# Layer 0 of the relational convolution: three of the four bases by the 15-product scheme instead of two, with weight loads, sum buffers, PSUM banks and share counting rescheduled

A Trainium2 kernel in Tile, reviewed for correctness before it was run.

## The reference

~~~python
import numpy as np
import jax
import jax.numpy as jnp
def _softmax(x, axis=-1):
    return jax.nn.softmax(x, axis=axis)
def _gelu(x):
    return jax.nn.gelu(x, approximate=True)
def _silu(x):
    return jax.nn.silu(x)
def _sigmoid(x):
    return jax.nn.sigmoid(x)
def _layernorm(x, axis=-1, eps=1e-05):
    m = jnp.mean(x, axis=axis, keepdims=True)
    v = jnp.var(x, axis=axis, keepdims=True)
    return (x - m) / jnp.sqrt(v + eps)
def _scatter_add(tgt, idx, src, axis=0):
    return tgt.at[idx].add(src)
def _segment_sum(src, seg, n):
    return jax.ops.segment_sum(src, seg, n)
kernel_name = 'mk_gnn_preln_d2_gnn_r8_a5563a'
def setup_inputs(seed: int=0):
    np.random.seed(seed)
    _w = jnp.asarray
    def _rec_inputs():
        import jax
        import jax.numpy as jnp
        _gk = jax.random.key(seed)
        x = -0.0005963 + 1.001 * jax.random.normal(jax.random.fold_in(_gk, 1), (384, 1024), jnp.float32)
        _s = jax.random.randint(jax.random.fold_in(_gk, 2), (6144,), 0, 384, jnp.int32)
        _d = jax.random.randint(jax.random.fold_in(_gk, 3), (6144,), 0, 384, jnp.int32)
        _loop = jnp.arange(384, dtype=jnp.int32)
        src = jnp.concatenate([_s, _d, _loop])
        dst = jnp.concatenate([_d, _s, _loop])
        _o = jnp.argsort(dst, stable=True)
        src = src[_o]
        dst = dst[_o]
        edge_type_5 = jax.random.randint(jax.random.fold_in(_gk, 12), (12672,), 0, 5, jnp.int32)
        edge_type_6 = jax.random.randint(jax.random.fold_in(_gk, 13), (12672,), 0, 6, jnp.int32)
        return (x, src, dst, edge_type_5, edge_type_6)
    x, src, dst, edge_type_5, edge_type_6 = _rec_inputs()
    def _L0_gnn_setup():
        import jax, jax.numpy as jnp
        import numpy as np
        N = 384
        E = 12288
        IN_F = 1024
        OUT_F = 1024
        H = 16
        D = OUT_F // H
        NUM_ETYPES = 4
        def _build_mask(edge_index, edge_type, edge_type_weights, dtype):
            src, dst = (edge_index[0], edge_index[1])
            w = jax.nn.softplus(edge_type_weights)
            mask = jnp.full((N, N), -jnp.inf, dtype=dtype)
            mask = mask.at[src, dst].set(w[edge_type - 1])
            diag = jnp.diagonal(mask)
            idx = jnp.arange(N)
            mask = mask.at[idx, idx].set(jnp.where(jnp.isneginf(diag), w[3], diag))
            return mask
        key = jax.random.key(seed)
        ks = jax.random.split(key, 20)
        p = lambda k, shape: jax.random.normal(k, shape, dtype=jnp.float32) * 0.02
        return {'x': jax.random.normal(ks[0], (N, IN_F), dtype=jnp.float32), 'edge_index': jax.random.randint(ks[1], (2, E), 0, N), 'edge_type': jax.random.randint(ks[2], (E,), 1, NUM_ETYPES + 1), 'edge_type_weights': jnp.ones((NUM_ETYPES,), jnp.float32) + 0.1 * jax.random.normal(ks[3], (NUM_ETYPES,), dtype=jnp.float32), 'wq': p(ks[4], (OUT_F, IN_F)), 'bq': p(ks[5], (OUT_F,)), 'wk': p(ks[6], (OUT_F, IN_F)), 'bk': p(ks[7], (OUT_F,)), 'wv': p(ks[8], (OUT_F, IN_F)), 'bv': p(ks[9], (OUT_F,)), 'wiq': p(ks[10], (OUT_F, OUT_F)), 'biq': p(ks[11], (OUT_F,)), 'wik': p(ks[12], (OUT_F, OUT_F)), 'bik': p(ks[13], (OUT_F,)), 'wiv': p(ks[14], (OUT_F, OUT_F)), 'biv': p(ks[15], (OUT_F,)), 'wo': p(ks[16], (OUT_F, OUT_F)), 'bo': p(ks[17], (OUT_F,))}
    _L0_gnn_all = _L0_gnn_setup()
    _L0_gnn_in = {k: v for k, v in _L0_gnn_all.items() if k in ('edge_type_weights', 'wq', 'bq', 'wk', 'bk', 'wv', 'bv', 'wiq', 'biq', 'wik', 'bik', 'wiv', 'biv', 'wo', 'bo')}
    del _L0_gnn_all
    def _L1_gnn_setup():
        import jax, jax.numpy as jnp
        import numpy as np
        N = 2048
        E = 32768
        HID = 1024
        D = 768
        R = 6
        B = 4
        L = 2
        BN_EPS = 1e-05
        LN_EPS = 1e-05
        def _rgcn_conv(x, src, dst, edge_type, basis, comp, root, bias):
            n = x.shape[0]
            W = jnp.einsum('rb,bio->rio', comp, basis)
            h_all = jnp.einsum('ni,rio->rno', x, W)
            counts = jnp.zeros((R, n), x.dtype).at[edge_type, dst].add(1.0)
            norm = 1.0 / counts[edge_type, dst]
            msg = h_all[edge_type, src] * norm[:, None]
            agg = jax.ops.segment_sum(msg, dst, num_segments=n)
            return agg + x @ root + bias
        def _batchnorm(x, gamma, beta):
            mean = jnp.mean(x, axis=0)
            var = jnp.var(x, axis=0)
            return gamma * (x - mean) * jax.lax.rsqrt(var + BN_EPS) + beta
        def _layernorm(x, gamma, beta):
            mean = jnp.mean(x, axis=-1, keepdims=True)
            var = jnp.var(x, axis=-1, keepdims=True)
            return gamma * (x - mean) * jax.lax.rsqrt(var + LN_EPS) + beta
        key = jax.random.key(seed)
        ks = jax.random.split(key, 16)
        s = 0.02
        return {'h_text': jax.random.normal(ks[0], (N, HID), jnp.float32), 'edge_index': jax.random.randint(ks[1], (2, E), 0, N, jnp.int32), 'edge_type': jax.random.randint(ks[2], (E,), 0, R, jnp.int32), 'w_in': jax.random.normal(ks[3], (HID, D), jnp.float32) * s, 'b_in': jnp.zeros((D,), jnp.float32), 'basis': jax.random.normal(ks[4], (L, B, D, D), jnp.float32) * s, 'comp': jax.random.normal(ks[5], (L, R, B), jnp.float32), 'root': jax.random.normal(ks[6], (L, D, D), jnp.float32) * s, 'conv_bias': jnp.zeros((L, D), jnp.float32), 'bn_gamma': jnp.ones((L, D), jnp.float32), 'bn_beta': jnp.zeros((L, D), jnp.float32), 'w_out': jax.random.normal(ks[7], (D, HID), jnp.float32) * s, 'b_out': jnp.zeros((HID,), jnp.float32), 'ln_gamma': jnp.ones((HID,), jnp.float32), 'ln_beta': jnp.zeros((HID,), jnp.float32)}
    _L1_gnn_all = _L1_gnn_setup()
    _L1_gnn_in = {k: v for k, v in _L1_gnn_all.items() if k in ('w_in', 'b_in', 'basis', 'comp', 'root', 'conv_bias', 'bn_gamma', 'bn_beta', 'w_out', 'b_out', 'ln_gamma', 'ln_beta')}
    del _L1_gnn_all
    return {'x': x, 'src': src, 'dst': dst, 'edge_type_5': edge_type_5, 'edge_type_6': edge_type_6, 'L0_gnn_edge_type_weights': _L0_gnn_in['edge_type_weights'], 'L0_gnn_wq': _L0_gnn_in['wq'], 'L0_gnn_bq': _L0_gnn_in['bq'], 'L0_gnn_wk': _L0_gnn_in['wk'], 'L0_gnn_bk': _L0_gnn_in['bk'], 'L0_gnn_wv': _L0_gnn_in['wv'], 'L0_gnn_bv': _L0_gnn_in['bv'], 'L0_gnn_wiq': _L0_gnn_in['wiq'], 'L0_gnn_biq': _L0_gnn_in['biq'], 'L0_gnn_wik': _L0_gnn_in['wik'], 'L0_gnn_bik': _L0_gnn_in['bik'], 'L0_gnn_wiv': _L0_gnn_in['wiv'], 'L0_gnn_biv': _L0_gnn_in['biv'], 'L0_gnn_wo': _L0_gnn_in['wo'], 'L0_gnn_bo': _L0_gnn_in['bo'], 'L1_gnn_w_in': _L1_gnn_in['w_in'], 'L1_gnn_b_in': _L1_gnn_in['b_in'], 'L1_gnn_basis': _L1_gnn_in['basis'], 'L1_gnn_comp': _L1_gnn_in['comp'], 'L1_gnn_root': _L1_gnn_in['root'], 'L1_gnn_conv_bias': _L1_gnn_in['conv_bias'], 'L1_gnn_bn_gamma': _L1_gnn_in['bn_gamma'], 'L1_gnn_bn_beta': _L1_gnn_in['bn_beta'], 'L1_gnn_w_out': _L1_gnn_in['w_out'], 'L1_gnn_b_out': _L1_gnn_in['b_out'], 'L1_gnn_ln_gamma': _L1_gnn_in['ln_gamma'], 'L1_gnn_ln_beta': _L1_gnn_in['ln_beta']}
def reference(x, src, dst, edge_type_5, edge_type_6, L0_gnn_edge_type_weights, L0_gnn_wq, L0_gnn_bq, L0_gnn_wk, L0_gnn_bk, L0_gnn_wv, L0_gnn_bv, L0_gnn_wiq, L0_gnn_biq, L0_gnn_wik, L0_gnn_bik, L0_gnn_wiv, L0_gnn_biv, L0_gnn_wo, L0_gnn_bo, L1_gnn_w_in, L1_gnn_b_in, L1_gnn_basis, L1_gnn_comp, L1_gnn_root, L1_gnn_conv_bias, L1_gnn_bn_gamma, L1_gnn_bn_beta, L1_gnn_w_out, L1_gnn_b_out, L1_gnn_ln_gamma, L1_gnn_ln_beta):
    import jax
    import jax.numpy as jnp
    def _L0_gnn_ref(x, edge_index, edge_type, edge_type_weights, wq, bq, wk, bk, wv, bv, wiq, biq, wik, bik, wiv, biv, wo, bo):
        import jax, jax.numpy as jnp
        import numpy as np
        N = 384
        E = 12288
        IN_F = 1024
        OUT_F = 1024
        H = 16
        D = OUT_F // H
        NUM_ETYPES = 4
        def _build_mask(edge_index, edge_type, edge_type_weights, dtype):
            src, dst = (edge_index[0], edge_index[1])
            w = jax.nn.softplus(edge_type_weights)
            mask = jnp.full((N, N), -jnp.inf, dtype=dtype)
            mask = mask.at[src, dst].set(w[edge_type - 1])
            diag = jnp.diagonal(mask)
            idx = jnp.arange(N)
            mask = mask.at[idx, idx].set(jnp.where(jnp.isneginf(diag), w[3], diag))
            return mask
        q = x @ wq.T + bq
        k = x @ wk.T + bk
        v = x @ wv.T + bv
        q2 = (q @ wiq.T + biq).reshape(N, H, D).transpose(1, 0, 2)
        k2 = (k @ wik.T + bik).reshape(N, H, D).transpose(1, 0, 2)
        v2 = (v @ wiv.T + biv).reshape(N, H, D).transpose(1, 0, 2)
        mask = _build_mask(edge_index, edge_type, edge_type_weights, x.dtype)
        scale = 1.0 / np.sqrt(D).astype(np.float32)
        scores = jnp.einsum('hnd,hmd->hnm', q2, k2) * scale + mask[None]
        attn = jax.nn.softmax(scores, axis=-1)
        out = jnp.einsum('hnm,hmd->hnd', attn, v2)
        out = out.transpose(1, 0, 2).reshape(N, OUT_F)
        return out @ wo.T + bo
    def _L1_gnn_ref(h_text, edge_index, edge_type, w_in, b_in, basis, comp, root, conv_bias, bn_gamma, bn_beta, w_out, b_out, ln_gamma, ln_beta):
        import jax, jax.numpy as jnp
        import numpy as np
        N = 2048
        E = 32768
        HID = 1024
        D = 768
        R = 6
        B = 4
        L = 2
        BN_EPS = 1e-05
        LN_EPS = 1e-05
        def _rgcn_conv(x, src, dst, edge_type, basis, comp, root, bias):
            n = x.shape[0]
            W = jnp.einsum('rb,bio->rio', comp, basis)
            h_all = jnp.einsum('ni,rio->rno', x, W)
            counts = jnp.zeros((R, n), x.dtype).at[edge_type, dst].add(1.0)
            norm = 1.0 / counts[edge_type, dst]
            msg = h_all[edge_type, src] * norm[:, None]
            agg = jax.ops.segment_sum(msg, dst, num_segments=n)
            return agg + x @ root + bias
        def _batchnorm(x, gamma, beta):
            mean = jnp.mean(x, axis=0)
            var = jnp.var(x, axis=0)
            return gamma * (x - mean) * jax.lax.rsqrt(var + BN_EPS) + beta
        def _layernorm(x, gamma, beta):
            mean = jnp.mean(x, axis=-1, keepdims=True)
            var = jnp.var(x, axis=-1, keepdims=True)
            return gamma * (x - mean) * jax.lax.rsqrt(var + LN_EPS) + beta
        src, dst = (edge_index[0], edge_index[1])
        x = jax.nn.relu(h_text @ w_in + b_in)
        for l in range(L):
            h_in = x
            x = _rgcn_conv(x, src, dst, edge_type, basis[l], comp[l], root[l], conv_bias[l])
            x = jax.nn.relu(x)
            x = x + h_in
            x = _batchnorm(x, bn_gamma[l], bn_beta[l])
        h_final = x @ w_out + b_out
        return _layernorm(h_final, ln_gamma, ln_beta)
    edge_index = jnp.stack([src, dst])
    h = jnp.maximum(_layernorm(x, axis=-1), 0.0)
    x = x + _L0_gnn_ref(h, edge_index, edge_type_5, L0_gnn_edge_type_weights, L0_gnn_wq, L0_gnn_bq, L0_gnn_wk, L0_gnn_bk, L0_gnn_wv, L0_gnn_bv, L0_gnn_wiq, L0_gnn_biq, L0_gnn_wik, L0_gnn_bik, L0_gnn_wiv, L0_gnn_biv, L0_gnn_wo, L0_gnn_bo)
    h = jnp.maximum(_layernorm(x, axis=-1), 0.0)
    x = x + _L1_gnn_ref(h, edge_index, edge_type_6, L1_gnn_w_in, L1_gnn_b_in, L1_gnn_basis, L1_gnn_comp, L1_gnn_root, L1_gnn_conv_bias, L1_gnn_bn_gamma, L1_gnn_bn_beta, L1_gnn_w_out, L1_gnn_b_out, L1_gnn_ln_gamma, L1_gnn_ln_beta)
    return x
~~~

## The kernel before

This version passed the check below.

Parts that the change does not touch are left out, as marked.

~~~python
import math
from contextlib import ExitStack
import numpy as np
import concourse.bass as bass
import concourse.tile as tile
from concourse import mybir
from concourse._compat import with_exitstack
F32 = mybir.dt.float32
F16 = mybir.dt.float16
BF16 = mybir.dt.bfloat16
I32 = mybir.dt.int32
AF = mybir.ActivationFunctionType
ALU = mybir.AluOpType
P = 128
N = 384
NT = N // P
E = 12672
EC = E // P
D = 1024
KD = D // P
H = 16
HD = D // H
DC = 768
KC = DC // P
HC = DC // 2
HC2 = DC // 3
HN = N // 2
R = 6
B = 4
L = 2
EPS = 1e-5
NEG = -1e30
MT = 4
PER = 27
PAD = MT * PER
DEALT = range(7, 21)
PIECES = (0, 1, 3, 6, 9, 12, 15, 18, 21, 24, PER)
MCELLS, ACELLS = N * N, N * R * N
X_SUMS = (
# ... lines 40 to 51 left out
W_SUMS = (
# ... lines 53 to 63 left out
PRODUCTS = (
# ... lines 65 to 72 left out
    (12, 12, 3, ((3, -1),)),
    (13, 13, 0, ((2, 1),)),
    (8, 11, 3, ((0, 1), (6, -1))),
    (14, 0, 1, ((0, 1), (2, 1))),
    (15, 14, 0, ((0, 1), (3, -1))),
    (0, 15, 3, ((1, -1),)),
    (16, 3, 0, ((6, -1),)),
)
NPROD = len(PRODUCTS)
BY_15 = 2
BQ, BK, BV, BIQ, BIK, BIV, B_IN, CB, GAM, BET, NCOL = 0, 8, 16, 24, 32, 40, 48, 54, 66, 78, 90
R_BO, R_BOUT, R_LNG, R_LNB = range(4)
@with_exitstack
def gnn_kernel(ctx: ExitStack, tc: tile.TileContext, out, x, edges, chunks, cols, rows, small,
               wq, wk, wv, wiq, wik, wiv, wo, w_in, basis, thirds, root, root_thirds, w_out):
    nc = tc.nc
    PSUM = bass.MemoryType.PSUM
    ctx.enter_context(tc.manual_schedule(engines={mybir.EngineType.PE, mybir.EngineType.Pool, mybir.EngineType.SP,
                                                  mybir.EngineType.DVE}))
    const = ctx.enter_context(tc.tile_pool(name="const", bufs=1))
    wpool = ctx.enter_context(tc.tile_pool(name="wpool", bufs=5))
    keep = ctx.enter_context(tc.tile_pool(name="keep", bufs=1))
    tiny = ctx.enter_context(tc.tile_pool(name="tiny", bufs=4))
    tables = ctx.enter_context(tc.tile_pool(name="tables", bufs=1, space=bass.MemoryType.DRAM))
    psum = ctx.enter_context(tc.tile_pool(name="psum", bufs=1, space=PSUM))
    ring = list(range(8))
    def bank(i, name):
        return psum.tile([P, 512], F32, tag=f"bank{i}", name=name)
    def next_bank(name, among=range(8)):
# ... lines 102 to 104 left out
        return bank(i, name)
    def load_rows(dst, src, whole=False):
        if len(src.shape) == 3 and src.shape[1] == P:
            n, _, size = src.shape
            flat = dst.rearrange("p k o -> p (k o)")
# ... lines 110 to 115 left out
    def wload(src, shape, name, whole=False):
        w = wpool.tile([P, *shape], F32, tag="w", name=name)
        load_rows(w, src, whole)
        return w
    turn = [0]
    def evacuate(dst, src, bias=None, relu=False):
        turn[0] ^= 1
        if turn[0]:
            if relu:
                nc.scalar.activation(dst, src, AF.Relu, bias=0.0 if bias is None else bias)
            elif bias is not None:
                nc.scalar.activation(dst, src, AF.Identity, bias=bias)
            else:
                nc.scalar.copy(dst, src)
        elif relu:
            if bias is None:
                nc.vector.tensor_scalar(dst, src, 0.0, None, ALU.max)
            else:
                nc.vector.tensor_scalar(dst, src, bias, 0.0, ALU.add, ALU.max)
        elif bias is not None:
            nc.vector.tensor_scalar(dst, src, bias, None, ALU.add)
        else:
            nc.vector.tensor_copy(dst, src)
    x_sb = keep.tile([P, NT, D], F32, name="x_sb")
# ... lines 140 to 142 left out
    nat = const.tile([EC, 3, P], I32, name="nat")
    nc.sync.dma_start(nat, chunks)
    nc.sync.dma_start(x_sb[:, NT - 1, :], x[(NT - 1) * P:, :])
    cell_n = const.tile([EC, P], F32, name="cell_n")
    keys_n = const.tile([EC, P], I32, name="keys_n")
    cols_sb = const.tile([P, NCOL], F32, name="cols_sb")
    nc.scalar.dma_start(cols_sb, cols)
    small_sb = const.tile([P, 52], F32, name="small_sb")
    jp = const.tile([P, P], I32, name="jp")
    nc.gpsimd.iota(jp, pattern=[[1, P]], base=0, channel_multiplier=-1)
    ident = const.tile([P, P], F32, name="ident")
    nc.vector.tensor_scalar(ident, jp, 0.0, None, ALU.is_equal)
    ones = const.tile([P, P], F32, name="ones")
    nc.gpsimd.memset(ones, 1.0)
    minus = const.tile([P, 1], F32, name="minus")
    nc.gpsimd.memset(minus, -1.0)
    eps = const.tile([P, 1], F32, name="eps")
    nc.vector.memset(eps, EPS)
    root_eps = const.tile([P, 1], F32, name="root_eps")
    nc.scalar.activation(root_eps, eps, AF.Sqrt)
    hT = keep.tile([P, KD, N], F32, tag="hT", name="hT")
# ... lines 164 to 166 left out
    mask8 = keep.tile([P, NT, N], F32, tag="mask8", name="mask8")
    def row_sums(src, n=2):
        st = tiny.tile([P, 4, 6], F32, tag="st", name="st")[:, :n, :]
# ... lines 170 to 172 left out
    def row_spread(st):
        mv = tiny.tile([P, 2], F32, tag="mv", name="mv")
        nc.vector.bn_aggr(mv, st.rearrange("p a b -> p (a b)"))
        sd = tiny.tile([P, 1], F32, tag="sd", name="sd")
# ... lines 177 to 193 left out
    mtab = [tables.tile([MCELLS + P, 1], F32, name=f"mtab{i}") for i in range(MT)]
    atab = [tables.tile([ACELLS + P, 1], F32, name=f"atab{i}") for i in range(2)]
    keys_d = tables.tile([PAD, P], I32, name="keys_d")
    def edge_steps(ep, none, zero):
        edges_i = ep.tile([P, 4, EC], I32, name="edges_i")
# ... lines 199 to 206 left out
        own = ep.tile([P, 2, PAD], F32, name="own")
        sr = ep.tile([P, EC], F32, name="sr")
        key = ep.tile([P, EC], F32, name="key")
# ... lines 210 to 213 left out
        part = ep.tile([P, 1], F32, name="part")
        nc.vector.tensor_scalar(part, jp[:, 0:1], -1.0, None, ALU.mult)
        away = ep.tile([P, 2, PAD], F32, name="away")
# ... lines 217 to 219 left out
        later = ep.tile([P, P], F32, name="later")
        nc.vector.tensor_scalar(later, jp, 0.0, None, ALU.is_gt)
        weigh = ep.tile([P, P], F32, name="weigh")
        nc.vector.tensor_scalar(weigh, later, 1023.0, 1.0, ALU.mult, ALU.add)
        yield
        sp = ep.tile([P, 3, 4], F32, name="sp")
# ... lines 226 to 233 left out
        count = const.tile([P, 2, PAD], F32, name="count")
        at = const.tile([P, 2, PAD], I32, name="at")
        def tables_in(r):
            return MT if r < EC - (MT - 1) * PER else MT - 1
        def find_cells(p):
            r0, r1 = PIECES[p:p + 2]
            nt = tables_in(r0)
            keys, cells = [ep.tile([P, MT * 3, P], I32, tag=tag, name=tag, bufs=bufs)[:, :nt * (r1 - r0)]
# ... lines 242 to 250 left out
            def find(i, row, mine, times, least):
                for n in range(nt * (r1 - r0)):
                    c = n // (r1 - r0) * PER + r0 + n % (r1 - r0)
                    same = ep.tile([P, P], F32, tag="same", name="same", bufs=2)
                    nc.vector.scalar_tensor_tensor(same, row[:, n, :], mine[:, c:c + 1], times,
                                                   ALU.is_equal, ALU.mult, accum_out=count[:, i, c:c + 1])
                off = ep.tile([P, MT, 3], F32, tag="off", name="off", bufs=2)[:, :nt, :r1 - r0]
# ... lines 258 to 284 left out
        code = ep.tile([P, EC], I32, name="code")
        nc.vector.tensor_scalar(code, edges_i[:, 2, :], 3.0, None, ALU.add)
        nc.vector.tensor_scalar(code, code, 3, None, ALU.bitwise_and)
        pick = ep.tile([P, EC], F32, name="pick")
        m_val = const.tile([P, EC], F32, name="m_val")
# ... lines 290 to 309 left out
        for i in range(EC - len(DEALT)):
            put_count()
            if i == 1:
                V = [mask8] + [ep.tile([P, NT, N], F32, tag=f"V{j}", name=f"V{j}") for j in range(1, MT)]
                for v, tab in zip(V, mtab):
                    nc.sync.dma_start(v, tab[:MCELLS, :].rearrange("(t p d) o -> p t (d o)", p=P, t=NT))
                for v in V[1:]:
                    given = ep.tile([P, NT, N], F32, tag="given", name="given")
                    nc.vector.tensor_scalar(given, v, 4.0 * NEG, None, ALU.is_gt)
                    nc.vector.copy_predicated(mask8, given.bitcast(I32), v)
                for n in range(NT):
                    blk = mask8[:, n, n * P:(n + 1) * P]
                    bare = ep.tile([P, P], F32, tag="bare", name="bare", bufs=2)
                    nc.vector.scalar_tensor_tensor(bare, blk, 4.0 * NEG, ident, ALU.is_lt, ALU.mult)
                    nc.vector.copy_predicated(blk, bare.bitcast(I32), sp[:, 2, 3:4].to_broadcast([P, P]))
    A = None
# ... lines 326 to 338 left out
    shared = {}
    def count_shares(r):
        ps = next_bank("ps_cnt", [i for i in range(8) if i not in taken])
        for j in range(2):
# ... lines 343 to 347 left out
        for j in range(2):
            if r + j + 4 < R:
                add_up(r + j + 4)
    def spread_shares(r):
        for half in range(2):
            nc.scalar.copy(sum_room[half * HD:(half + 1) * HD, 5], sum_room[HD:, 4])
        nc.scalar.copy(sum_room[HD:, 4], sum_room[:HD, 4])
        for j in range(2):
            shared[r + j] = sum_room[:, 4 + j]
    def share(r):
        nc.vector.tensor_tensor(A[:, r], A[:, r], shared.pop(r)[:, None, :].to_broadcast([P, NT, N]), ALU.mult)
    with ExitStack() as inner:
        ap = inner.enter_context(tc.tile_pool(name="attn", bufs=2))
        def act_tile(name):
            return ap.tile([P, KD, N], F32, tag="T", name=name, bufs=4)
# ... lines 363 to 378 left out
        def open_banks(name):
            pb, pc, pa = [next_bank(name)[:, :HN] for _ in range(3)]
            return pa, pb, pc
        def first_parts(on_start, between):
            name, dst, src, bias = "q", act_tile("q"), hT, BQ
            for part, wt_ in enumerate(w_start):
# ... lines 385 to 405 left out
        boB = ap.tile([P, D], F32, name="boB", bufs=1)
        with tc.tile_pool(name="edge", bufs=1, side="right") as ep:
            none = ep.tile([P, NT * N], F32, tag="V1", name="none")
            nc.gpsimd.memset(none, 8.0 * NEG)
            zero = ep.tile([P, NT * N], F32, tag="V2", name="zero")
            nc.gpsimd.memset(zero, 0.0)
            xn = ap.tile([P, NT, D], F32, tag="T", name="xn", bufs=4)
            with tc.manual_schedule(engines={mybir.EngineType.Activation}):
                def norm_by_halves(t, mv, sd):
                    nc.vector.reciprocal(sd, sd)
                    off = tiny.tile([P, 1], F32, tag="off1", name="off1")
# ... lines 417 to 443 left out
            T = {}
            def sum_tile(i):
                return ep.tile([P, 4, HN], F32, tag=f"T{i}", name="T")
# ... lines 447 to 449 left out
            def prepare():
# ... lines 451 to 453 left out
                S.append(output_sums(loaded[-1], ep.tile([P, 4, 4, P], F32, tag="S", name="S", bufs=2)))
# ... lines 455 to 512 left out
            VS = [sum_tile(i).rearrange("p k n -> p (k n)")[:, :512].rearrange("p (k n) -> p k n", k=4)
# ... lines 514 to 517 left out
            def output_weights(half):
                if half:
                    T1, T2, T3, T4 = [t[:, i] for t in [ep.tile([P, 2, 4, 256], F32, tag="S", name="T", bufs=2)
                                                        for _ in range(2)] for i in range(2)]
                else:
                    T1, T2, T3, T4 = [ep.tile([P, 4, 256], F32, tag=tag, name="T", bufs=bufs)
# ... lines 524 to 528 left out
            v2 = ap.tile([P, NT, D], F32, tag="T", name="v2", bufs=4)
            VT = [output_weights(half) for half in range(2)]
# ... lines 531 to 577 left out
        late = ctx.enter_context(tc.tile_pool(name="late", bufs=1, side="right"))
        soft_stack = ExitStack()
        soft = soft_stack.enter_context(tc.tile_pool(name="soft", bufs=1, side="right"))
        At = late.tile([P, B, NT, N], F32, name="At")
        A = late.tile([P, R, NT, N], F32, tag="A", name="A")
        sum_room = late.tile([P, 6, N], F32, name="sum_room")
        prA = keep.tile([P, KD, N], F32, tag="hT", name="prA")
        prB = soft.tile([P, KD, N], F32, name="prB")
# ... lines 586 to 588 left out
        STEPS = (H // 2) * NT
# ... lines 590 to 603 left out
        def reduced(g):
            t = g % NT
            tops = tiny.tile([P, 2], F32, tag="top", name="top")
            s = []
            for j, ps in enumerate(score.pop(g)):
                s.append(soft.tile([P, N], F32, tag="s", name="s", bufs=4))
# ... lines 610 to 612 left out
        def exponents(g):
            s, tops = spread.pop(g)
            total[g] = tiny.tile([P, 2], F32, tag="total", name="total")
# ... lines 616 to 618 left out
        def normalise(g):
            inv = tiny.tile([P, 2], F32, tag="inv", name="inv")
# ... lines 621 to 653 left out
        LEAD = 5
# ... lines 655 to 669 left out
        for g in range(0, STEPS, 2):
# ... lines 671 to 695 left out
            if f + 3 == STEPS:
# ... lines 697 to 699 left out
                parts = {}
                def load_third(b, t):
                    parts[b, t] = wload(thirds[b, t], (KC, HC2), "w_c")
                for b, t in ((0, 2), (0, 1), (0, 0), (1, 2), (1, 1)):
# ... lines 704 to 707 left out
        xtp = ctx.enter_context(tc.tile_pool(name="xtp", bufs=2, side="right"))
        spare = xtp.tile([P, 3, 4, HN], F32, tag="XT", name="spare")
        XT = xtp.tile([P, KC, N], F32, tag="XT", name="XT")
        T = {}
        S = At.rearrange("p b t n -> p (b t n)")
        S = [S[:, i * 2048:(i + 1) * 2048].rearrange("p (i k o) -> p i k o", i=4, k=4) for i in range(2)]
        a = [[[w_x[oc // 3][:, i * 4:i * 4 + 4, oc % 3 * P:(oc % 3 + 1) * P] for i in range(2)]
              for oc in (2 * p, 2 * p + 1)] for p in range(3)]
        xn = ap.tile([P, NT, D], F32, tag="T", name="xn", bufs=4)
# ... lines 717 to 721 left out
        OS = [space[:, i * 512:(i + 1) * 512].rearrange("p (k n) -> p k n", k=4) for i in range(4)]
        hspace = keep.tile([P, 3, 4, 256], F32, tag="hT", name="hspace")
        OT = [[space[:, 2304 + i * 1024:2304 + (i + 1) * 1024].rearrange("p (k n) -> p k n", k=4) for i in range(4)],
              [hspace[:, i] for i in range(3)] + [keep.tile([P, 4, 256], F32, tag="mask8", name="mspace")]]
# ... lines 726 to 739 left out
        st = [tiny.tile([P, 4, 6], F32, tag="st", name="st") for _ in range(NT)]
# ... lines 741 to 772 left out
        h2T = keep.tile([P, KD, N], F32, tag="hT", name="h2T")
        T4 = keep.tile([P, 4, HN], F32, tag="mask8", name="T4")
# ... lines 775 to 784 left out
        tabs = [tab[:ACELLS, :].rearrange("(t p r d) o -> r p t (d o)", p=P, r=R, t=NT) for tab in atab]
        def load_counts():
            for r in range(R):
                nc.sync.dma_start(A[:, r], tabs[1][r])
# ... lines 789 to 806 left out
        x_sums = {i: flat[:, n * N:(n + 1) * N].rearrange("p (c n) -> p c n", c=3)
                  for n, i in enumerate((7, 8, 9, 10, 11, 12, 13, 15, 16, None, 6, 14))}
        features = [XT]
        w_places = [[flat[:, i * DC:(i + 1) * DC].rearrange("p (c o) -> p c o", c=3) for i in (3, 4)], [], []]
        free_from, w_sums = {}, {}
        used = {i: max([k for k, p in enumerate(PRODUCTS) if p[1] == i] + [w[5] for w in W_SUMS if i in (w[2], w[4])])
                for i in [w[0] for w in W_SUMS]}
        def signed_sum(dst, sa, a, sb, b):
            if sa > 0:
                nc.vector.tensor_tensor(dst, a, b, ALU.add if sb > 0 else ALU.subtract)
            elif sb > 0:
                nc.vector.tensor_tensor(dst, b, a, ALU.subtract)
            else:
                nc.vector.scalar_tensor_tensor(dst, a, -1.0, b, ALU.mult, ALU.subtract)
        def x_block(i):
            return features[0][:, i % 2 * 3:i % 2 * 3 + 3, i // 2 * P:(i // 2 + 1) * P] if i < 6 else x_sums[i]
        def w_block(g, i):
            return parts[g, i % 3][:, i // 3 * 3:i // 3 * 3 + 3, :] if i < 6 else w_sums[g, i]
        def sum_features(i, cs=slice(0, 3)):
            dst, sa, a, sb, b = X_SUMS[i]
            signed_sum(x_sums[dst][:, cs], sa, x_block(a)[:, cs], sb, x_block(b)[:, cs])
        def sum_weights(g, i):
            dst, sa, a, sb, b, step = W_SUMS[i]
            kind, base = min(g, BY_15), max(g - BY_15, 0) * NPROD
            n, place = min(enumerate(w_places[kind]), key=lambda p: (free_from.get((kind, p[0]), -99), p[0]))
            assert free_from.get((kind, n), -99) < base + step, (g, i)
            free_from[kind, n] = base + used[dst]
            w_sums[g, dst] = place
            signed_sum(place, sa, w_block(g, a), sb, w_block(g, b))
        rest = lambda: None
        for p in range(3):
            s = S[p % 2]
            if p == 2:
                banks.append(open_banks("ps_x"))
                first_products(2)
            pa, pb, pc = banks[p]
            quads = [[XT[:, 2 * p + o, j * HN:(j + 1) * HN] for j in range(2)] for o in range(2)]
            bs = [cols_sb[:, B_IN + 2 * p + o:][:, :1] for o in range(2)]
            def add_quad(quad, ps):
# ... lines 846 to 870 left out
            if p == 0:
                output_sums(a[2], S[0])
            elif p == 1:
                for i, x in enumerate(X_SUMS):
                    if x[0] in (6, 14):
                        sum_features(i)
# ... lines 877 to 883 left out
    with tc.tile_pool(name="conv", bufs=1) as cp:
        def block(X, n, i):
            return X.rearrange("p (c i) n -> p i c n", i=2)[:, i, :, n * P:(n + 1) * P]
        x_all = cp.tile([P, 4 * 3 * N], F32, name="x_all")
        x_room = [x_all[:, i * 3 * N:(i + 1) * 3 * N] for i in range(4)]
        room2 = keep.tile([P, KD * N], F32, tag="hT", name="room2")
        mroom = keep.tile([P, 6, HN], F32, tag="mask8", name="mroom")
        def node_sums(X):
            S = [v.rearrange("p (c n) -> p c n", c=3) for v in
# ... lines 893 to 912 left out
        def load_basis(b):
            w = basis_loads[:]
            basis_loads.clear()
            return w + [wload(basis[b - BY_15, part], (2, DC), "w_c") for part in range(len(w), 3)]
        w_room = cp.tile([P, 3, HC2], F32, name="w_room")
        w_places[0] += [v.rearrange("p (c o) -> p c o", c=3) for v in
                        [mroom.rearrange("p c n -> p (c n)")[:, :DC]] + [room2[:, i * DC:(i + 1) * DC] for i in range(4)]]
        w_places[0].append(w_room)
        w_places[1] += [x_all[:, i * DC:(i + 1) * DC].rearrange("p (c o) -> p c o", c=3) for i in range(2, 6)] + [w_room]
        w_places[2] += [w_room] + [room2[:, i * DC:(i + 1) * DC].rearrange("p (c o) -> p c o", c=3) for i in range(4)]
        held, third = [], []
        def free_banks():
            return [i for i in range(8) if i not in held]
        chain, begun = {}, set()
        def product(g, k, b):
            x, w, c, targets = PRODUCTS[k]
            start = (g, c) not in chain
            if start:
                bank_ = next_bank("ps_g", free_banks())
                held.append(ring[-1])
                chain[g, c] = bank_[:, :HC2], ring[-1]
            ps, index = chain[g, c]
            x, w = x_block(x), w_block(g, w)
            for j in range(3):
                nc.tensor.matmul(ps, x[:, j], w[:, j], start=start and j == 0, stop=(j == 2),
                                 skip_group_check=not start)
            for to, sign in targets:
                n, t = to // 3, to % 3
                dst = H_[:, b, n, t * HC2:(t + 1) * HC2]
                if (g, to) in begun:
                    nc.vector.tensor_tensor(dst, dst, ps, ALU.add if sign > 0 else ALU.subtract)
                elif sign > 0:
                    nc.scalar.copy(dst, ps)
                else:
                    nc.scalar.activation(dst, ps, AF.Identity, scale=-1.0)
                begun.add((g, to))
            if not any(p[2] == c for p in PRODUCTS[k + 1:]):
                held.remove(index)
        def first_uses():
            first = {}
            for x in X_SUMS[::-1]:
                first[x[0]] = min([first.get(x[0], 99)] + [k for k, p in enumerate(PRODUCTS) if p[0] == x[0]])
                for a in (x[2], x[4]):
                    first[a] = min(first.get(a, 99), first[x[0]])
            return [(first[x[0]] - 3, i) for i, x in enumerate(X_SUMS) if x[0] not in (6, 14)]
        def bases_by_15():
            todo = [(g * NPROD + w[5], 1, g, i) for g in range(BY_15) for i, w in enumerate(W_SUMS) if g or i > 1]
            todo += [(step, 2, 0, i) for step, i in first_uses()]
            todo = sorted(todo + [(NPROD + 13, 3, 0, 0)] + [(NPROD + k, 4, 0, c) for c, k in enumerate((7, 8))])
            place = None
            for step in range(NPROD * BY_15):
                g, k = step // NPROD, step % NPROD
                while todo and todo[0][0] <= step:
                    _, kind, *what = todo.pop(0)
                    if kind == 1:
                        sum_weights(*what)
                    elif kind == 2:
                        sum_features(what[1])
                    elif kind == 3:
                        third.append(node_sums(XT))
                    else:
                        third.append(weight_sums(basis_loads, what[1]))
                product(g, k, g)
                if (g, k) == (0, 7):
                    load_third(1, 0)
                    place = H_[:, 3].rearrange("p t d -> p (t d)")[:, :2 * DC].rearrange("p (i d) -> p i d", i=2)
                    load_rows(place, basis[0, 2])
                elif (g, k) in ((0, 10), (0, 14)):
                    basis_loads.append(wload(basis[0, len(basis_loads)], (2, DC), "w_c"))
                    if k == 14:
                        basis_loads.append(place)
                        load_counts()
        def shares(*rs):
            return lambda: [share(r) for r in rs]
        def mixes(l, r, *bs):
            return lambda: mix(l, r, At, bs)
        sum_flat = sum_room.rearrange("p r n -> p (r n)")
        asides = [[v.rearrange("p (t n) -> p t n", t=NT) for v in places] for places in
                  ((x_room[3], sum_flat[:, :1152]), (sum_flat[:, 1152:], mroom.rearrange("p c n -> p (c n)")))]
        def mix_aside(l, n, r, b):
            w = small_sb[:, 4 + (l * R + r) * B + b:][:, :1]
            nc.scalar.activation(asides[l][n % 2], A[:, r], AF.Identity, scale=w)
            nc.gpsimd.dma_start(At[:, b], asides[l][n % 2], accum_op=ALU.add)
        between = {(0, 2, 2): lambda: count_shares(0),
                   (0, 2, 3): lambda: [spread_shares(0), share(0), share(1), count_shares(2)],
                   (0, 3, 0): lambda: [mix(0, 0, At, (0, 1)), spread_shares(2), share(2), share(3),
                                       mix(0, 0, At, (2, 3))],
                   (0, 3, 1): lambda: [count_shares(4), mix_aside(0, 0, 1, 2), mix(0, 1, At, (0, 1))],
                   (0, 3, 3): lambda: [spread_shares(4), share(4), share(5), mix_aside(0, 1, 1, 3)],
                   (0, 3, 4): lambda: [mix_aside(0, 2, 2, 2)] + [mix(0, r, At, (0, 1)) for r in range(2, R)],
                   (0, 4, 0): lambda: mix_aside(0, 3, 2, 3),
                   (0, 4, 1): lambda: mix_aside(0, 4, 3, 2),
                   (0, 4, 2): lambda: [next(first_sum)] + list(first_features) + [mix(0, r, At, (3,)) for r in range(3, R)]
                   + [mix(0, r, At, (2,)) for r in range(4, R)]}
# ... lines 1007 to 1017 left out
        def x_quarter(i, j):
            return XT[:, i * 3:i * 3 + 3, j * HN:(j + 1) * HN]
        def root_block(p, o, i):
            return root_w[p][:, i * 3:i * 3 + 3, o * P:(o + 1) * P]
        def root_sums(p):
            S = x_all[:, 1536 + p % 2 * 1536:][:, :1536].rearrange("p (i c o) -> p i c o", i=4, c=3)
            return output_sums([[root_block(p, o, i) for i in range(2)] for o in range(2)], S)
        root_S = []
        def root_feature_sum(i):
            place = (sum_room.rearrange("p r n -> p (r n)") if i % 2 else x_all)[:, i // 2 * 576:(i // 2 + 1) * 576]
            root_T.append(place.rearrange("p (c n) -> p c n", c=3))
            x, y = [(x_quarter(0, 1), x_quarter(0, 0)), (x_quarter(1, 1), root_T[0]), (x_quarter(1, 1), x_quarter(0, 1)),
                    (x_quarter(1, 0), root_T[min(i, 1)])][i]
            nc.vector.tensor_tensor(root_T[i], x, y, ALU.subtract)
        def early_features():
            features[0] = XN
            x_sums.update({x: x_all[:, n * N:(n + 1) * N].rearrange("p (c n) -> p c n", c=3)
                           for n, x in enumerate((13, 15, 16, None, 7, 8, 9, 10, 11, 12, 6, 14))})
            for n, x in enumerate(X_SUMS):
                if x[0] in (6, 14):
                    sum_features(n)
        def second_bases():
            todo = [(g * NPROD + w[5], 1, BY_15 + g, i) for g in range(B) for i, w in enumerate(W_SUMS) if g or i > 3]
            todo = sorted(todo + [(step, 2, 0, i) for step, i in first_uses() if i != 1])
            sites = {1 + 2 * n: [mixes(1, 0, b)] for n, b in enumerate((1, 2, 3, 0))}
            done = [1] * B
            for n in range(14):
# ... lines 1045 to 1047 left out
            for step, r, b in ((24, 1, 0), (39, 2, 0), (39, 3, 0), (54, 4, 0)):
                sites.setdefault(step, []).append(mixes(1, r, b))
            last = NPROD * B - 1
            sites.setdefault(last - 1, []).extend([lambda: root_feature_sum(0), lambda: root_feature_sum(1)])
            sites.setdefault(last - 2, []).append(lambda: root_S.append(root_sums(0)))
            for step in range(NPROD * B):
                b, k = step // NPROD, step % NPROD
                while todo and todo[0][0] <= step:
                    _, kind, *what = todo.pop(0)
                    if kind == 1:
                        sum_weights(*what)
                    else:
                        sum_features(what[1])
                product(BY_15 + b, k, b)
                for f in sites.pop(step, ()):
                    f()
                if k in (7, 10, 14):
                    g, t = b + (1 if k == 7 else 2), {7: 0, 10: 2, 14: 1}[k]
                    if g < B:
                        load_third(BY_15 + g, t)
                    elif g == B:
                        root_w.append(wload(root_thirds[len(root_w)], (KC, HC2), "w_c"))
        def second_root(rest):
            def times(ps, x, y, start=False):
                for c in range(3):
                    nc.tensor.matmul(ps, x[:, c], y[:, c], start=start and c == 0, stop=(c == 2),
                                     skip_group_check=not start)
            shares_ = share_sums()
            for p in range(3):
                s, T = root_S[p], root_T
                pa, pb, pc = [next_bank("ps_c", range(8))[:, :HN] for _ in range(3)]
                quads = [[XN[:, 2 * p + o, j * HN:(j + 1) * HN] for j in range(2)] for o in range(2)]
                bs = [cols_sb[:, CB + KC + 2 * p + o:][:, :1] for o in range(2)]
                times(pa, root_block(p, 0, 0), x_quarter(0, 0), True)
                nc.scalar.activation(quads[0][0], pa, AF.Identity, bias=bs[0])
# ... lines 1083 to 1105 left out
                    times(pa, x, root_T[3])
                    nc.scalar.activation(quad, pa, AF.Identity, bias=b)
            return rest
        def go_between(*site):
            between.pop(site, lambda: None)()
        for l in range(L):
            H_ = cp.tile([P, B, NT, DC], F32, tag="H", name="H")
            rest = lambda: None
            if l == 0:
                bases_by_15()
                w = load_basis(BY_15)
                S, T = third[-1], weight_sums(w, 2)
            else:
                second_bases()
            for b in () if l else range(BY_15, B):
                hs = [[H_[:, b, n, i * HC:(i + 1) * HC] for i in range(2)] for n in range(NT)]
                among = [i for i in range(8) if i not in taken[-1:]]
                if b == BY_15:
                    pa, pe, pf, pb, pc = [next_bank("ps_g", among)[:, :N] for _ in range(5)]
                    taken[:] = ring[-4:] + ring[-5:-4]
                else:
                    pe, pf, pb, pc, pa = [next_bank("ps_g", among)[:, :N] for _ in range(5)]
                    taken[:] = ring[-5:]
                kept = ring[-2:]
                def times(ps, x, y, start=False):
                    for c in range(3):
                        nc.tensor.matmul(ps, x[:, c], y(c), start=start and c == 0, stop=(c == 2),
                                         skip_group_check=not start)
                for c in range(3):
                    for ps, n, i, o, first in ((pa, 0, 0, 0, True), (pe, 2, 0, 0, True), (pf, 2, 0, 1, True),
                                               (pb, 0, 1, 0, True), (pe, 2, 1, 0, False), (pf, 2, 1, 1, False)):
                        nc.tensor.matmul(ps, block(XT, n, i)[:, c], w[c][:, i, o * HC:(o + 1) * HC],
                                         start=(first and c == 0), stop=(c == 2 and (i == 1 or ps is pa)))
                    if c == 0:
                        rest()
                        T4 = last_sums(w, T[1])
                    go_between(l, b, c)
                nc.scalar.copy(hs[0][0], pa)
                nc.vector.tensor_tensor(hs[0][0], hs[0][0], pb, ALU.add)
# ... lines 1145 to 1153 left out
                nc.vector.tensor_tensor(hs[1][1], hs[1][1], pa, ALU.add)
                def rest(pa=pa, X=XT, T4=T4, dst=hs[1][0]):
                    times(pa, block(X, 1, 1), lambda c: T4[:, c])
                    nc.scalar.copy(dst, pa)
                go_between(l, b, 3)
                if b + 1 < B:
                    w = load_basis(b + 1)
                    T = weight_sums(w)
                go_between(l, b, 4)
            XN = xtp.tile([P, KC, N], F32, tag="XT", name="XN")
            def h(o, i):
                return H_.rearrange("p b n d -> p (b n) d")[:, i * 6:i * 6 + 6, o * P:(o + 1) * P]
            def feature_sums(p):
                s0, s1, s3 = [v.rearrange("p (c o) -> p c o", c=6) for v in spaces[p % 2 * 3:][:3]]
                o0, o1 = 2 * p, 2 * p + 1
                S.append((s0, s1, h(o1, 0), s3))
                for dst, x, y, op in ((s0, h(o1, 0), h(o1, 1), ALU.add), (s1, s0, h(o0, 0), ALU.subtract),
                                      (h(o1, 0), h(o0, 0), h(o1, 0), ALU.subtract),
                                      (s3, h(o0, 1), s1, ALU.subtract)):
# ... lines 1173 to 1178 left out
            else:
                spaces += [x_all[:, i * 768:(i + 1) * 768] for i in range(5)]
                first_sum = share_sums()
                w = [wload(root[part], (2, DC), "w_c") for part in range(3)]
                pr = [next_bank("ps_c", [i for i in range(8) if i not in kept])[:, :N] for _ in range(KC)]
            for k in () if l else range(KC):
                for o in range(KC):
                    nc.tensor.matmul(pr[o], w[k // 2][:, k % 2, o * P:(o + 1) * P], XT[:, k, :], start=(k == 0),
                                     stop=(k == KC - 1))
                if k == 0:
                    rest()
                go_between(l, B, k)
            if l + 1 < L:
                for g, t in ((0, 2), (0, 1), (0, 0), (1, 2), (1, 1)):
                    load_third(BY_15 + g, t)
            else:
                room = late.tile([P, R * NT * N], F32, tag="A", name="room")
                spaces += [room[:, 3 * D + i * 768:3 * D + (i + 1) * 768] for i in (4, 3, 2, 0, 1)]
                rowsB = room[:, :2 * D].rearrange("p (j d) -> p j d", j=2)
                for j, r in enumerate((R_BOUT, R_LNG)):
                    nc.scalar.dma_start(rowsB[:, j, :], rows[r:r + 1, :].to_broadcast([P, D]))
                w_end = [wload(w_out[part], (2, D), "w_out") for part in range(3)]
# ... lines 1201 to 1211 left out
            def measure(o):
                nc.vector.scalar_tensor_tensor(XN[:, o, :], XN[:, o, :], 0.0, XT[:, o, :], ALU.max, ALU.add)
                st = tiny.tile([P, 6], F32, tag="stb", name="stb")
                nc.vector.bn_stats(st, XN[:, o, :])
                mv = tiny.tile([P, 2], F32, tag="mvb", name="mvb")
                nc.vector.bn_aggr(mv, st)
                sc = tiny.tile([P, 3], F32, tag="sc", name="sc")
                nc.scalar.activation(sc[:, 0:1], mv[:, 1:2], AF.Sqrt, bias=eps)
                return o, mv, sc
            def normalise_layer(o, mv, sc):
                c = l * KC + o
                nc.vector.reciprocal(sc[:, 0:1], sc[:, 0:1])
                nc.vector.tensor_tensor(sc[:, 1:2], sc[:, 0:1], cols_sb[:, GAM + c:GAM + c + 1], ALU.mult)
                nc.vector.scalar_tensor_tensor(sc[:, 2:3], mv[:, 0:1], sc[:, 1:2], cols_sb[:, BET + c:BET + c + 1],
                                               ALU.mult, ALU.subtract, reverse1=True)
                if o < 4:
                    nc.scalar.activation(XN[:, o, :], XN[:, o, :], AF.Identity, bias=sc[:, 2:3], scale=sc[:, 1:2])
                else:
                    nc.vector.tensor_scalar(XN[:, o, :], XN[:, o, :], sc[:, 1:2], sc[:, 2:3], ALU.mult, ALU.add)
            def begin(o):
                c = l * KC + o
                nc.scalar.activation(XN[:, o, :], pr[o], AF.Identity, bias=cols_sb[:, CB + c:CB + c + 1])
            def times(ps, x, y, start=False, stop=True):
                for c in range(6):
                    nc.tensor.matmul(ps, x[:, c], y[:, c], start=start and c == 0, stop=stop and c == 5,
                                     skip_group_check=True)
            if l == 0:
# ... lines 1239 to 1241 left out
            for _ in first_features:
                pass
            pairs = KC // 2
            def take(o, j, ps):
                dst = XN[:, o, j * HN:(j + 1) * HN]
                nc.vector.tensor_tensor(dst, dst, ps, ALU.add)
            def first_of(p):
# ... lines 1249 to 1254 left out
            else:
                for p in range(pairs):
                    times(pr[2 * p][:, :HN], h(2 * p, 1), q(1, 0))
                for o in range(KC):
                    begin(o)
            take(0, 0, pa)
# ... lines 1261 to 1265 left out
            for p in range(pairs):
# ... lines 1267 to 1272 left out
                if ready:
                    normalise_layer(*ready)
                if last and l + 1 < L:
                    early_features()
                next(sums, None)
# ... lines 1278 to 1280 left out
                for i in ((), (0,), (1, 2))[p] if l + 1 < L else ():
                    sum_weights(BY_15, i)
                if l + 1 == L:
                    out_sums(*(((0, 2), (1, 2), (2, 2), (3, 2)) if last else ((2, p),)))
# ... lines 1285 to 1317 left out
            XT = XN
        hf_ = cp.tile([P, NT, D], F32, tag="H", name="hf")
        OS = [mroom.rearrange("p c n -> p (c n)")[:, i * N:(i + 1) * N] for i in range(3)] + [room2[:, :N]]
        OS = [v.rearrange("p (c n) -> p c n", c=3) for v in OS]
# ... lines 1322 to 1326 left out
        st = [tiny.tile([P, 4, 6], F32, tag="st", name="st") for _ in range(NT)]
# ... lines 1328 to 1332 left out
        def finish(t):
# ... lines 1334 to 1337 left out
            if aside:
                nc.vector.reciprocal(sd, sd)
                off = tiny.tile([P, 1], F32, tag="off1", name="off1")
# ... lines 1341 to 1410 left out
def kernel(**inputs):
# ... lines 1412 to 1439 left out
    args = [nc.dram_tensor(k, v.shape, mybir.dt.from_np(v.dtype), kind="ExternalInput").ap()
            for k, v in arrays.items()]
    out = nc.dram_tensor("out", (N, D), F32, kind="ExternalOutput").ap()
# ... lines 1443 to 1446 left out
~~~

## The change

The change raises `BY_15` from 2 to 3, so that the third basis of layer 0 also uses the cheaper 15-product block multiplication and only the fourth keeps the older scheme. The third basis shares the sum buffers of the second. The prefetch of thirds follows the rolling pattern that layer 1 already uses, and one part of the last basis is parked in the still empty `XN` tile. Share counting, which ran between matmuls of the old third basis, moves to products 10 and 14 of the new one.

~~~diff
--- before.py
+++ after.py
@@ -78,9 +78,9 @@
     (0, 15, 3, ((1, -1),)),
     (16, 3, 0, ((6, -1),)),
 )
 NPROD = len(PRODUCTS)
-BY_15 = 2
+BY_15 = 3
 BQ, BK, BV, BIQ, BIK, BIV, B_IN, CB, GAM, BET, NCOL = 0, 8, 16, 24, 32, 40, 48, 54, 66, 78, 90
 R_BO, R_BOUT, R_LNG, R_LNB = range(4)
 @with_exitstack
 def gnn_kernel(ctx: ExitStack, tc: tile.TileContext, out, x, edges, chunks, cols, rows, small,
@@ -826,9 +826,9 @@
             dst, sa, a, sb, b = X_SUMS[i]
             signed_sum(x_sums[dst][:, cs], sa, x_block(a)[:, cs], sb, x_block(b)[:, cs])
         def sum_weights(g, i):
             dst, sa, a, sb, b, step = W_SUMS[i]
-            kind, base = min(g, BY_15), max(g - BY_15, 0) * NPROD
+            kind, base = (min(g, 1), max(g - 1, 0) * NPROD) if g < BY_15 else (2, (g - BY_15) * NPROD)
             n, place = min(enumerate(w_places[kind]), key=lambda p: (free_from.get((kind, p[0]), -99), p[0]))
             assert free_from.get((kind, n), -99) < base + step, (g, i)
             free_from[kind, n] = base + used[dst]
             w_sums[g, dst] = place
@@ -957,10 +957,11 @@
             return [(first[x[0]] - 3, i) for i, x in enumerate(X_SUMS) if x[0] not in (6, 14)]
         def bases_by_15():
             todo = [(g * NPROD + w[5], 1, g, i) for g in range(BY_15) for i, w in enumerate(W_SUMS) if g or i > 1]
             todo += [(step, 2, 0, i) for step, i in first_uses()]
-            todo = sorted(todo + [(NPROD + 13, 3, 0, 0)] + [(NPROD + k, 4, 0, c) for c, k in enumerate((7, 8))])
-            place = None
+            end = NPROD * (BY_15 - 1)
+            todo = sorted(todo + [(end + 13, 3, 0, 0)] + [(end + k, 4, 0, c) for c, k in enumerate((7, 8))])
+            place = XN.rearrange("p c n -> p (c n)")[:, :2 * DC].rearrange("p (i d) -> p i d", i=2)
             for step in range(NPROD * BY_15):
                 g, k = step // NPROD, step % NPROD
                 while todo and todo[0][0] <= step:
                     _, kind, *what = todo.pop(0)
@@ -972,17 +973,22 @@
                         third.append(node_sums(XT))
                     else:
                         third.append(weight_sums(basis_loads, what[1]))
                 product(g, k, g)
-                if (g, k) == (0, 7):
-                    load_third(1, 0)
-                    place = H_[:, 3].rearrange("p t d -> p (t d)")[:, :2 * DC].rearrange("p (i d) -> p i d", i=2)
-                    load_rows(place, basis[0, 2])
-                elif (g, k) in ((0, 10), (0, 14)):
+                if k == 7 and g + 1 < BY_15:
+                    load_third(g + 1, 0)
+                    if g + 2 == BY_15:
+                        load_rows(place, basis[0, 2])
+                        load_counts()
+                elif k in (10, 14) and g + 2 < BY_15:
+                    load_third(g + 2, 2 if k == 10 else 1)
+                elif k in (10, 14) and g + 2 == BY_15:
                     basis_loads.append(wload(basis[0, len(basis_loads)], (2, DC), "w_c"))
                     if k == 14:
                         basis_loads.append(place)
-                        load_counts()
+                if g == 2 and k in (10, 14):
+                    taken[:] = held
+                    go_between(0, g, k)
         def shares(*rs):
             return lambda: [share(r) for r in rs]
         def mixes(l, r, *bs):
             return lambda: mix(l, r, At, bs)
@@ -992,10 +998,10 @@
         def mix_aside(l, n, r, b):
             w = small_sb[:, 4 + (l * R + r) * B + b:][:, :1]
             nc.scalar.activation(asides[l][n % 2], A[:, r], AF.Identity, scale=w)
             nc.gpsimd.dma_start(At[:, b], asides[l][n % 2], accum_op=ALU.add)
-        between = {(0, 2, 2): lambda: count_shares(0),
-                   (0, 2, 3): lambda: [spread_shares(0), share(0), share(1), count_shares(2)],
+        between = {(0, 2, 10): lambda: count_shares(0),
+                   (0, 2, 14): lambda: [spread_shares(0), share(0), share(1), count_shares(2)],
                    (0, 3, 0): lambda: [mix(0, 0, At, (0, 1)), spread_shares(2), share(2), share(3),
                                        mix(0, 0, At, (2, 3))],
                    (0, 3, 1): lambda: [count_shares(4), mix_aside(0, 0, 1, 2), mix(0, 1, At, (0, 1))],
                    (0, 3, 3): lambda: [spread_shares(4), share(4), share(5), mix_aside(0, 1, 1, 3)],
@@ -1111,8 +1117,9 @@
         for l in range(L):
             H_ = cp.tile([P, B, NT, DC], F32, tag="H", name="H")
             rest = lambda: None
             if l == 0:
+                XN = xtp.tile([P, KC, N], F32, tag="XT", name="XN")
                 bases_by_15()
                 w = load_basis(BY_15)
                 S, T = third[-1], weight_sums(w, 2)
             else:
@@ -1159,9 +1166,10 @@
                 if b + 1 < B:
                     w = load_basis(b + 1)
                     T = weight_sums(w)
                 go_between(l, b, 4)
-            XN = xtp.tile([P, KC, N], F32, tag="XT", name="XN")
+            if l:
+                XN = xtp.tile([P, KC, N], F32, tag="XT", name="XN")
             def h(o, i):
                 return H_.rearrange("p b n d -> p (b n) d")[:, i * 6:i * 6 + 6, o * P:(o + 1) * P]
             def feature_sums(p):
                 s0, s1, s3 = [v.rearrange("p (c o) -> p c o", c=6) for v in spaces[p % 2 * 3:][:3]]
~~~

## The check

The check is the build for the chip, then a run in the instruction-level simulator with its race detector on. The run must end, and the outputs must be finite and agree with the reference within bounds. The ways it can end:

A. it passes
B. a data race: two accesses to the same memory (SBUF, PSUM or DRAM) that nothing orders, a PSUM bank conflict among them
C. a semaphore race: a wait that different increments can meet, or an increment or clear that is not ordered with a wait and can change what the wait sees
D. deadlock or hang: instructions wait on each other for ever, whether the build finds the cycle, the simulator stops, or the run times out
E. NaN or inf turns up in an output or on the way
F. wrong values: finite, but they differ from the reference by more than the check allows
G. a read of memory that was never written or still holds another tile's data, or an access out of bounds
H. the build refuses the kernel: no space, an operand or instruction that the hardware rules do not allow, or a check of the builder such as low-precision accumulation
I. the chip stops the program with an error

## The review, before the run

**Weight-sum places.** `kind` is 0 for g=0 and 1 for g=1 and g=2 (bases 0 and 15); layer 1 keeps kind 2 with `(g - BY_15) * NPROD`. `w_places[1]` has five places (four in `x_all`, plus `w_room`). Layer 1 already runs four bases through five places with the same steps, so the `assert` on `free_from` should hold. Placement for g=0 and g=1 is unchanged. The doubt is that g=2 starts from a rotated state. `node_sums` (step 43) and `weight_sums` (37, 38) write buffers whose definitions are not shown, and could hit a live sum. `w_places[1]` starts at column 1536 of `x_all`, which leaves room for four node sums of 384 below it. Probably safe.

**Weight slots.** `wpool` has five slots. The first five thirds fill them, then come (1,0), (2,2), (2,1), (2,0) and two basis parts. Each waits for products and weight sums that are issued without needing that load. `load_basis(3)` finds three entries and loads nothing more. This is safe.

**`place` in `XN`.** It needs 1536 of 2304 floats. `XN` is the third tile of tag `XT` with `bufs=2`, so it takes the slot of `spare`, which appears to serve only the input projection. `begin(o)` overwrites it after the matmuls of basis 3, an order Tile derives from the accesses. The closure reads `XN` after its assignment. `if l:` keeps the layer-1 tile where it was.

**Counts.** `load_counts()` at (1,7) precedes `count_shares(0)` at (2,10). `taken[:] = held` keeps open chains out of the counting bank; by k=14 every chain is closed and `taken` is empty. The first write into `At` by `mix` stays at (0,3,0), after the last 15-product.

**PSUM banks of the remaining basis.** This place deserves the least trust. The loop `range(BY_15, B)` now has one trip, b=3, and that trip satisfies `b == BY_15`. It takes the branch `pa, pe, pf, pb, pc = [...]`, where `pa` is allocated first. Before the change the last trip took the other branch, `pe, pf, pb, pc, pa = [...]`, with `pa` last.

`kept = ring[-2:]` follows both branches and was not changed. Before, it came out of the last trip as {pc, pa}; now it is {pb, pc}. `taken` is corrected for the first branch by `ring[-4:] + ring[-5:-4]`; `kept` is not.

With the ring as r0..r7, `pa` to `pc` are r0..r4 and `kept` is {r3, r4}. The root multiplication asks for `KC` = 6 banks among those `not in kept`. There are exactly six, so `pa`'s bank r0 is among them whatever the order. If `count_shares(4)` has used r5, then `pr` is r6, r7, r0, r1, r2, r5, and `pr[2]` is on `pa`'s bank.

`pa` is not finished by then. The trip leaves `def rest(pa=pa, ...)`, which runs `times(pa, block(X, 1, 1), ...)` with `start=False` and then `nc.scalar.copy(dst, pa)`. With no b=4, `rest` runs in the root loop under `if k == 0: rest()`, after all six matmuls of k=0.

Each bank tag has one buffer. The first matmul into `pr[2]` needs the slot of the old `pa` tile. That tile is released only after its last accessors, the matmuls and the copy in `rest`. PE is under `manual_schedule`, so those matmuls stand behind the `pr[2]` matmul on the same engine and cannot pass it. The write waits for a release that lies behind itself. The slot allocator should find this cycle during the build.

If the slot were handed over anyway, `rest` would add into the root sums. Nothing in the code suggests such a handover.

**Numerics and host.** Three bases by the 15-product scheme add little rounding in fp32. The host split of `basis` and `thirds` is hidden, but kernel indices such as `basis[b - BY_15, part]` suggest it follows the constant.

A 6%, B 2%, C 1%, D 78%, E 1%, F 5%, G 3%, H 4%, I 0%

Forecast: D

## The result

The version deadlocked.

~~~text
DeadlockException: Deadlock detected!
Tile ps_c_4104 (needed by I-4110, InstMatmult from kernel.py::1194) is waiting for a slot of tag 'bank3' of pool 'psum' (bufs=1); all of that tag's slots are held by ps_g_4014.
Tile w_c_4172 (needed by I-4173, InstDMACopy from kernel.py::113) is waiting for a slot of tag 'w' of pool 'wpool' (bufs=5); all of that tag's slots are held by w_c_4096, w_c_4098, w_c_4100, w_c_4162, w_c_4167.
If the tiles on a line above must be live at the same time, raise bufs= for their tag or give some of them another tag.
  line 1451, in kernel: with tile.TileContext(nc) as tc:
~~~

## The repair

A later version passed the same check. Against the failing version:

~~~diff
--- before.py
+++ after.py
@@ -1121,24 +1121,20 @@
                 XN = xtp.tile([P, KC, N], F32, tag="XT", name="XN")
                 bases_by_15()
                 w = load_basis(BY_15)
                 S, T = third[-1], weight_sums(w, 2)
             else:
                 second_bases()
             for b in () if l else range(BY_15, B):
                 hs = [[H_[:, b, n, i * HC:(i + 1) * HC] for i in range(2)] for n in range(NT)]
                 among = [i for i in range(8) if i not in taken[-1:]]
-                if b == BY_15:
-                    pa, pe, pf, pb, pc = [next_bank("ps_g", among)[:, :N] for _ in range(5)]
-                    taken[:] = ring[-4:] + ring[-5:-4]
-                else:
-                    pe, pf, pb, pc, pa = [next_bank("ps_g", among)[:, :N] for _ in range(5)]
-                    taken[:] = ring[-5:]
+                pe, pf, pb, pc, pa = [next_bank("ps_g", among)[:, :N] for _ in range(5)]
+                taken[:] = ring[-5:]
                 kept = ring[-2:]
                 def times(ps, x, y, start=False):
                     for c in range(3):
                         nc.tensor.matmul(ps, x[:, c], y(c), start=start and c == 0, stop=(c == 2),
                                          skip_group_check=not start)
                 for c in range(3):
                     for ps, n, i, o, first in ((pa, 0, 0, 0, True), (pe, 2, 0, 0, True), (pf, 2, 0, 1, True),
                                                (pb, 0, 1, 0, True), (pe, 2, 1, 0, False), (pf, 2, 1, 1, False)):
                         nc.tensor.matmul(ps, block(XT, n, i)[:, c], w[c][:, i, o * HC:(o + 1) * HC],
~~~

## Why

The fault lies between two pieces of code that the change left alone and the new value of `BY_15`. The loop `for b in () if l else range(BY_15, B):` ran for b=2 and b=3 before. With `BY_15 = 3` and `B = 4` it runs once, for b=3. That trip meets `if b == BY_15:` and so allocates `pa, pe, pf, pb, pc`, with `pa` first. The old last trip took the other branch, with `pa` last.

`kept = ring[-2:]` stands after both branches. It is meant to hold back the banks still in use when the root multiplication begins. With `pa` last it gave {pc, pa}; with `pa` first it gives {pb, pc}. The root line `next_bank("ps_c", [i for i in range(8) if i not in kept])` takes `KC` = 6 banks out of the six that remain, so `pa`'s bank must be one of them.

Call the ring r0 to r7 and let each choice move its bank to the end. The five tiles take r0 to r4, with `pa` on r0. `count_shares(4)` at site (0, 3, 1) avoids those five and takes r5. The root tiles are then r6, r7, r0, r1, r2, r5, so `pr[2]` falls on `pa`'s bank.

In code order the holder `pa` is created first. The root loop then issues the six matmuls of k=0, and only afterwards `if k == 0: rest()`. `rest` holds `times(pa, ...)` and `nc.scalar.copy(dst, pa)`, the last accesses of `pa`. The waiter is the third matmul of k=0. It needs the bank's only slot, which is released after `rest`. PE is under `manual_schedule`, so the matmuls in `rest` cannot pass the waiter. The waiter waits for something behind itself.

The message agrees. If the numbers run on without gaps and each root load is a tile and one DMA, w_c_4096, 4098 and 4100 are the three root parts. ps_c_4102 to 4107 are then `pr`, and I-4108 onwards the matmuls. ps_c_4104 is then `pr[2]`, and I-4110 its first matmul.

The second line follows from the first. The three root parts cannot be released while PE stands still, and two further tiles hold the other slots. By name and order these are the first thirds for layer 1, and w_c_4172 is the next. More `bufs` for `wpool` would not free PE.

The repair always allocates `pe, pf, pb, pc, pa`. Then `kept` is {pc, pa}, and no root tile can take `pa`'s bank. This removes the cycle and does not merely silence the check, and the kernel keeps `BY_15 = 3`. The line `taken[:] = ring[-5:]` goes along with the order: the set of five banks is the same in either form, and its last entry matters only to a next trip, of which there is none. The repair drops the test and the branch that ran, and keeps the body of the `else`, which had become dead, as the only form. The passing version changes nothing in `wpool`, the `XN` placement, the `w_places` or the share sites, so none of these needed repair.

The hidden lines of `next_bank` leave the rotation unproved, and no number ties ps_g_4014 to `pa` directly. That `rest` is the only late user seen, and that the stuck tile is the third, make it the reading that fits the code shown.

## On a chip

The build stopped, so no program reached a chip. As the code stands, a wait on PE for a release that later PE instructions must bring about would hang there too; this rests on the code, and no hardware run is shown.

## The review in hindsight

The review was right, and named the mechanism before the result. The step that decided it was to ask which branch the only remaining trip takes, and then to follow the line after the branch: "`taken` is corrected for the first branch by `ring[-4:] + ring[-5:-4]`; `kept` is not." The count of six banks wanted out of six available then closed the case for any ring order, given only that `next_bank` moves each choice to the end of the ring, as `held.append(ring[-1])` suggests.

Its conditional forecast that `pr[2]` sits on `pa`'s bank matches the waiting tile as counted from the numbers. It did not foresee the second line, on `wpool`. That line is a consequence, and the passing version left those slots alone, so its finding that the weight slots are safe stands. No real flaw is to be named.

## What to carry to other kernels

When a constant shortens a loop, work out which branch the first and the last trip now take; a single trip is both at once. A pick of buffers by position that the loop leaves to later code, such as the last two of a ring, depends on the allocation order of that last trip. For every deferred closure, list the tiles it still holds and check that no tile first written before its call can take their slots on an engine that runs in program order. When a deadlock message has several lines, find the wait that blocks an engine on its own later work before raising any `bufs`.
